# A change to a kernel

A Trainium2 kernel in raw Bass. Each change is traced through the code before it is run; then its result is given, and at the end why.

## The inputs

From the reference program:

~~~python
kernel_name = 'mk_flamingo_gated_d4_seqx_r8_96be85'
~~~

The reference program's inputs, by name, type and shape:

~~~text
x: float32 [4, 256, 256]
ctx_1024: float32 [4, 256, 128]
g_xattn: float32 [4]
g_ffn: float32 [4]
L0_xattn_Wq: float32 [128, 128]
L0_xattn_bq: float32 [128]
L0_xattn_Wk: float32 [128, 128]
L0_xattn_bk: float32 [128]
L0_ffn_gate_w: float32 [64, 256]
L0_ffn_w_gate: float32 [64, 256, 128]
L0_ffn_w_up: float32 [64, 256, 128]
L0_ffn_w_down: float32 [64, 128, 256]
L1_xattn_in_proj_w: float32 [256, 128]
L1_xattn_conv_w: float32 [256, 4]
L1_xattn_conv_b: float32 [256]
L1_xattn_x_proj_w: float32 [40, 256]
L1_xattn_dt_proj_w: float32 [256, 8]
L1_xattn_dt_proj_b: float32 [256]
L1_xattn_A_log: float32 [256, 16]
L1_xattn_D: float32 [256]
L1_ffn_A: float32 [64, 16, 256]
L1_ffn_B: float32 [64, 256, 16]
L1_ffn_W: float32 [256, 256]
L1_ffn_bias: float32 [256]
L2_xattn_Wq: float32 [256, 2048]
L2_xattn_Wk: float32 [128, 2048]
L2_xattn_Wv: float32 [128, 2048]
L2_xattn_Wo: float32 [2048, 256]
L2_xattn_gq: float32 [128]
L2_xattn_gk: float32 [128]
L2_ffn_Wr: float32 [8, 256]
L2_ffn_Wg: float32 [8, 176, 256]
L2_ffn_Wu: float32 [8, 176, 256]
L2_ffn_Wd: float32 [8, 256, 176]
L2_ffn_Wsg: float32 [352, 256]
L2_ffn_Wsu: float32 [352, 256]
L2_ffn_Wsd: float32 [256, 352]
L3_xattn_in_proj_w: float32 [256, 128]
L3_xattn_conv_w: float32 [256, 1, 4]
L3_xattn_conv_b: float32 [256]
L3_xattn_x_proj_w: float32 [40, 256]
L3_xattn_dt_proj_w: float32 [256, 8]
L3_xattn_dt_proj_b: float32 [256]
L3_xattn_A_log: float32 [256, 16]
L3_xattn_D: float32 [256]
L3_ffn_gate_w: float32 [32, 256]
L3_ffn_Wg: float32 [32, 256, 96]
L3_ffn_Wu: float32 [32, 256, 96]
L3_ffn_Wd: float32 [32, 96, 256]
L3_ffn_cWg: float32 [16, 256, 128]
L3_ffn_cWu: float32 [16, 256, 128]
L3_ffn_cWd: float32 [16, 128, 256]
~~~

## The kernel

This version passes the check below. Parts that the changes do not touch are left out, as marked.

~~~python
from contextlib import ExitStack
import concourse.bass as bass
from concourse import mybir
F32 = mybir.dt.float32
BF16 = mybir.dt.bfloat16
I32 = mybir.dt.int32
U32 = mybir.dt.uint32
ALU = mybir.AluOpType
ACT = mybir.ActivationFunctionType
AX_X = mybir.AxisListType.X
ds = bass.ds
P = 128
B, S, D = 4, 256, 256
C = 128
T = B * S
NT = T // P
HD = D // P
TPB = S // P
HALF = 512
# ... lines 20 to 22 left out
SSM_AT = 16800
ARENA = 32768
# ... lines 25 to 41 left out
def flamingo_kernel(nc, A, out):
    with ExitStack() as ctx:
        def sb(name, shape, dt=F32):
            return ctx.enter_context(nc.sbuf_tensor(name, shape, dt))
# ... lines 46 to 48 left out
        bank = [ctx.enter_context(nc.psum_tensor(f"bank{i}", [P, HALF], F32)) for i in range(8)]
# ... lines 50 to 53 left out
        ident = sb("ident", [P, P])
# ... lines 55 to 62 left out
        def area(at, *shape):
            n = 1
            for k in shape:
                n *= k
            assert at + n <= ARENA, (at, n)
            v = arena[:, at:at + n]
            if len(shape) == 2:
                v = v.rearrange("p (a b) -> p a b", a=shape[0])
            elif len(shape) == 3:
                v = v.rearrange("p (a b c) -> p a b c", a=shape[0], b=shape[1])
            return v
# ... lines 74 to 97 left out
        def prep_sp(sp):
# ... lines 99 to 105 left out
            sp.dma_start(gates[:, 0, :], A["g_xattn"].rearrange("(a n) -> a n", a=1).to_broadcast([P, LAYERS])).then_inc(s_ld_g, 16)
            sp.dma_start(gates[:, 1, :], A["g_ffn"].rearrange("(a n) -> a n", a=1).to_broadcast([P, LAYERS])).then_inc(s_ld_g, 16)
# ... lines 108 to 114 left out
        def prep_pe(pe, first, last_group):
            if first == 0:
                pe.wait_ge(s_const, 2)
            for n in range(first, last_group):
                blocks, dst = prep_groups[n]
                if n == 0:
                    pe.wait_ge(s_ld_ctx, 16)
# ... lines 122 to 128 stand in the diff
                at = 0
                for src in blocks:
                    rows = src.shape[0]
# ... lines 132 to 134 left out
        def prep_act(act, first, last_group):
            for n in range(first, last_group):
                blocks, dst = prep_groups[n]
                act.wait_ge(s_prep_t, n + 1)
                nc.scalar.copy(dst, bank[n % 2][0:dst.shape[0], 0:dst.shape[1]]).then_inc(s_prep, 1)
# ... lines 140 to 183 left out
        DI, DS, DR, DC = 256, 16, 8, 4
        HC = DI // P
        NB = 4
        GB = DS // NB
        GROUPS = B * GB * HC
        PAD = 4 + S
        bc_rows = nc.dram_tensor("bc_rows", [2, B, 2 * DS, S], F32, kind="Internal").ap()
        ssm_y = sb("ssm_y", [P, 2, B, HC, S])
        at = SSM_AT
# ... lines 193 to 202 left out
        at = ssm_tmp
# ... lines 204 to 221 left out
        s_ld_ssm = sem("s_ld_ssm")
# ... lines 223 to 240 left out
        s_ssm_sum = sem("s_ssm_sum")
# ... lines 242 to 248 stand in the diff
            ([dt_rows[:, m, c, :] for m in range(2) for c in range(HC)], dtT[:, :, :].rearrange("p a b -> p (a b)")),
        ]
        def ssm_loads_sp(sp):
            for m, name in enumerate(SSM):
# ... lines 253 to 260 left out
                    (ssm_A[:, m, :, :], A[name + "A_log"].rearrange("(c p) n -> p c n", p=P)),
# ... lines 262 to 269 stand in the diff
        def ssm_bank(i):
            return bank[4 + i]
        def ssm_in_pe(pe, m):
            if m:
                pe.wait_ge(s_ssm_y, B * HC)
                pe.wait_ge(s_f0_ye, PAIRS)
# ... lines 276 to 281 left out
        def ssm_in_act(act, m):
            if m:
                act.wait_ge(s_ssm_sum, GROUPS)
# ... lines 285 to 294 left out
        def ssm_in_dve(dve, m):
# ... lines 296 to 302 stand in the diff
            v = ssm_v[:, c, :].rearrange("p (b l) -> p b l", b=B)
# ... lines 304 to 327 left out
        def ssm_dt_act(act, m):
# ... lines 329 to 333 left out
            for c in range(HC):
                nc.scalar.activation(ssm_y[:, m, :, c, :], ssm_u[:, c, :].rearrange("p (b l) -> p b l", b=B), ACT.Copy,
                                     scale=ssm_par[:, 2, m, c:c + 1])
                for h in range(2):
                    cols = slice(h * HALF, (h + 1) * HALF)
                    act.wait_ge(s_sp_dtp, 4 * m + 2 * c + h + 1)
                    bias = ssm_par[:, 1, m, c:c + 1]
# ... lines 341 to 369 left out
        def ssm_load_sp(sp, m, b, g):
            n = m * B * GB + b * GB + g
            sp.wait_ge(s_ssm_in, HC * (n - 1))
            sp.wait_ge(s_ssm_hC, HC * (n - 1))
            if g == 0 and isinstance(b, int) and b == 0:
                sp.wait_ge(s_sp_bc, 16 * (m + 1))
                sp.wait_ge(s_sp_done, m + 1)
            for k in range(2):
                ssm_row_sp(sp, m, b, g, k)
# ... lines 379 to 395 left out
        def ssm_in_product(dve, m, b, j):
            g, c = j // HC, j % HC
            q = m * GROUPS + b * GB * HC + j
            turns = (m * B + b) * (GB // 2) + g // 2
            dve.wait_ge(s_ssm_B[g % 2], turns * 16 + 16)
            if not (isinstance(b, int) and m == 0 and b == 0 and j < 1):
                dve.wait_ge(s_ssm_h, q)
            nc.vector.tensor_tensor(ssm_in.rearrange("p (n l) -> p n l", n=NB),
                                    ssm_B[:, g % 2, :].rearrange("p (n l) -> p n l", n=NB),
                                    ssm_du[:, c, ds(b * S, S)].unsqueeze(1).to_broadcast([P, NB, S]),
                                    ALU.mult).then_inc(s_ssm_in, 1)
        def ssm_scan(dve, m, b, j):
            q = m * GROUPS + b * GB * HC + j
            dve.wait_ge(s_ssm_in, q + 1)
            dve.wait_ge(s_ssm_decay, q + 1)
            if not (isinstance(b, int) and m == 0 and b == 0 and j < 2):
                dve.wait_ge(s_ssm_hC, q - 1)
            nc.vector.tensor_tensor_scan(ssm_h[:, j % 2, :], ssm_decay[:, j % 2, :], ssm_in, 0.0,
                                         ALU.mult, ALU.add).then_inc(s_ssm_h, 1)
# ... lines 415 to 459 left out
        def ssm_out_dve(dve, m, b):
            for c in range(HC):
                dve.wait_ge(s_ssm_red, b * GB * HC + (GB - 1) * HC + c + 1)
                row = ssm_y[:, m, ds(b, 1), c, :].rearrange("p a l -> p (a l)")
                nc.vector.tensor_tensor(row, row, ssm_acc[:, c, :], ALU.add).then_inc(s_ssm_red_y, 1)
# ... lines 465 to 632 left out
        PAIRS = E0 // 2
        RING, WRING, TURN = 4, 8, 8
# ... lines 635 to 638 left out
        at = 0
# ... lines 640 to 689 left out
        s_f0_w = [sem(f"s_f0_w{r}") for r in range(WRING)]
# ... lines 691 to 716 left out
        share, spent, f0_work = sum(cost) / PAIRS, 0.0, [[] for n in range(PAIRS)]
# ... lines 718 to 916 left out
            def step(n, r, m):
                act.wait_ge(s_f0_T, n + 1)
                if n >= 2:
                    act.wait_ge(s_f0_gu, n - 1)
                nc.scalar.copy(f0_xgT[:, m, :], bank[m][:, :]).then_inc(s_f0_xgT, 1)
# ... lines 922 to 1048 left out
        l1_free = F0_W + NT * S
# ... lines 1050 to 1059 left out
        s_l1_ld = sem("s_l1_ld")
# ... lines 1061 to 1064 left out
        s_l1_mv = sem("s_l1_mv")
# ... lines 1066 to 1080 left out
        def turn_pe(pe, groups, banks, written, copied, loads={}):
            for n, (blocks, dst) in enumerate(groups):
                if n in loads:
                    (loaded, base), count = loads[n]
                    pe.wait_ge(loaded, base + count)
                if n >= 2:
                    pe.wait_ge(copied[0], copied[1] + n - 1)
                at = 0
                for src in blocks:
                    rows = src.shape[0]
                    last = nc.tensor.transpose(bank[banks[n % 2]][0:src.shape[1], at:at + rows], src, ident[0:rows, 0:rows])
                    at += rows
                last.then_inc(written[0], 1)
        def turn_act(act, groups, banks, written, copied):
            for n, (blocks, dst) in enumerate(groups):
                act.wait_ge(written[0], written[1] + n + 1)
                nc.scalar.copy(dst, bank[banks[n % 2]][0:dst.shape[0], 0:dst.shape[1]]).then_inc(copied[0], 1)
# ... lines 1098 to 1183 left out
            def add(i):
                dve.wait_ge(s_l1_out, i + 1)
                V.scalar_tensor_tensor(out=x[:, i, :], in0=bank[i % 2][:, 0:D], scalar=tanh_g[:, 1, 1:2], in1=x[:, i, :],
                                       op0=ALU.mult, op1=ALU.add).then_inc(s_l1_x, 1)
                norm_stats(dve, (i,), s_l1_x, i + 1)
# ... lines 1189 to 1210 left out
        H, HB = 16, 4
        L2_SCALE_EPS = EPS * P
        at = l1_free + 2 * AR + K1 * A1
# ... lines 1214 to 1244 left out
        s_x_wo_ld = sem("s_x_wo_ld")
        s_x_wk = [(s_f0_w[4 + r], 48 * PAIRS // WRING) for r in range(2)]
        s_x_vo = [(s_f0_w[6 + r], 48 * PAIRS // WRING) for r in range(2)]
        (s_x_K, s_x_Kc, s_x_ksq, s_x_kve, s_x_rk, s_x_khat, s_x_kt, s_x_kTc, s_x_q, s_x_qc, s_x_qsq, s_x_ss,
         s_x_qve, s_x_rq, s_x_S, s_x_top, s_x_max, s_x_exp, s_x_inv, s_x_M, s_x_Pt, s_x_PTc, s_x_O, s_x_Oc, s_x_wo,
         s_x_add) = (sem("s_x_" + n) for n in (
# ... lines 1251 to 1253 left out
        def after(eng, sem_, value):
            if not (isinstance(value, int) and value <= 0):
                if isinstance(sem_, tuple):
# ... lines 1257 to 1262 stand in the diff
            sp.dma_start(x_gqk[:, 0:1], A["L2_xattn_gq"].rearrange("(p a) -> p a", a=1)).then_inc(s_x_g, 16)
# ... lines 1264 to 1280 left out
            def head(i, k):
                h = i * HB + k
                if beyond(h + 2):
                    return
                sp.wait_ge(s_x_K, 2 * h + 2)
                load_k(h + 2, k % 2)
                sp.wait_ge(s_x_q, 2 * h + 2)
# ... lines 1288 to 1303 stand in the diff
                for p in range(2):
# ... lines 1305 to 1336 left out
            def keys_turn(g, r):
                pe.wait_ge(s_x_khat, g + 1)
                for n in range(2):
# ... lines 1340 to 1344 left out
                    for t in range(4):
                        last = nc.tensor.transpose(bank[n][:, t * P:(t + 1) * P], x_k[:, NT * r + 4 * n + t, :], ident[:, :])
                    last.then_inc(s_x_kt, 1)
            def piece(i, k, b):
# ... lines 1349 to 1354 stand in the diff
                    queries(h + 1, r, 1, turns)
                elif b == 1:
# ... lines 1357 to 1365 left out
            def scores(s, h, r, b):
                if b % 2 == 0:
                    pe.wait_ge(s_x_qc, 2 * h + b // 2 + 1)
                    pe.wait_ge(s_x_kTc, 2 * h + b // 2 + 1)
# ... lines 1370 to 1401 left out
            def step(i, k, b, ago=2):
                h = i * HB + k
                s = i * (HB * B) + (k * B + b)
                scores(s, h, k % 2, b)
                if ago >= 1:
                    turned(s - 1, (b - 1) % B)
                if ago >= 2:
                    back = b < 2
                    project_out(s - 2, h - back, (k - back) % 2, (b - 2) % B)
                piece(i, k, b)
                if ago >= 1:
                    mixed(s - 1, (b - 1) % B)
            pe.wait_ge(s_l1_mv, NT)
# ... lines 1415 to 1417 left out
# ... lines 1418 to 1433 stand in the diff
            mixed(end - 1, B - 1)
            project_out(end - 1, H - 1, (H - 1) % 2, B - 1)
        def x_act(act):
            def keys_copy(g, r, banks):
                for p in range(2):
                    act.wait_ge(s_x_K, 2 * g + p + 1)
                    after(act, s_x_kt, 2 * g - 2)
                    nc.scalar.copy(x_k[:, NT * r + 4 * p:NT * r + 4 * p + 4, :],
                                   bank[banks[p]][:, :].rearrange("p (t n) -> p t n", t=4)).then_inc(s_x_Kc, 1)
            def keys_squares(g, r, n):
                act.wait_ge(s_x_Kc, 2 * g + n + 1)
                after(act, s_x_kve, g)
                for t in range(4 * n, 4 * n + 4):
                    last = nc.scalar.activation(x_ksq[:, t, :], x_k[:, NT * r + t, :], ACT.Square,
                                                accum_out=x_kss[:, t:t + 1])
                last.then_inc(s_x_ksq, 1)
            def queries_copy(g, r, n):
                act.wait_ge(s_x_q, 2 * g + n + 1)
                after(act, s_x_S, 4 * g - (4 if n else 6))
                nc.scalar.copy(x_qT[:, r, n * HALF:(n + 1) * HALF], bank[2][:, :]).then_inc(s_x_qc, 1)
# ... lines 1454 to 1457 left out
            def wv_copy(g):
                after(act, s_x_vT, g + 1)
                after(act, s_x_M, g)
                nc.scalar.copy(x_wvT, bank[0][:, 0:P]).then_inc(s_x_vTc[0], 1)
# ... lines 1462 to 1466 left out
            def keys_turn_copy(g, r):
                if isinstance(g, int) and g == 0:
                    act.wait_ge(s_x_gqk, 1)
                for n in range(2):
                    act.wait_ge(s_x_kt, 2 * g + n + 1)
                    after(act, s_x_S, 4 * g - 4)
                    nc.scalar.activation(x_kT[:, r, n * HALF:(n + 1) * HALF], bank[n][:, :], ACT.Copy,
                                         scale=x_gqk[:, 0:1]).then_inc(s_x_kTc, 1)
            def piece(i, k, b):
# ... lines 1476 to 1481 stand in the diff
                    queries_copy(h + 1, r, 1)
                    if h >= 0 if isinstance(h, int) else True:
# ... lines 1484 to 1494 left out
            def turned_copy(s, b):
                act.wait_ge(s_x_Pt, s + 1)
                after(act, s_x_O, s - 1)
                nc.scalar.copy(x_PT[:, b % 2, :], bank[6][:, :]).then_inc(s_x_PTc, 1)
            def step(i, k, b, first=False):
# ... lines 1500 to 1504 left out
                for t in range(TPB):
                    last = nc.scalar.activation(x_P[:, b % 2, t * S:(t + 1) * S], bank[4 + b % 2][:, t * S:(t + 1) * S], ACT.Exp,
                                                bias=x_nb[:, b % 2, t:t + 1], scale=x_rq[:, k % 2, TPB * b + t:TPB * b + t + 1],
# ... lines 1508 to 1515 stand in the diff
            norm_act(act, 3)
# ... lines 1517 to 1532 stand in the diff
# ... lines 1533 to 1550 left out
            def add(s, b):
                dve.wait_ge(s_x_wo, s + 1)
                dve.wait_ge(s_x_inv, s + 1)
                after(dve, s_x_add, s)
                for t in range(TPB):
                    row = x[:, TPB * b + t, :]
                    last = V.scalar_tensor_tensor(out=row, in0=bank[3][:, t * D:(t + 1) * D], scalar=x_inv[:, b, t:t + 1], in1=row,
                                                  op0=ALU.mult, op1=ALU.add)
                last.then_inc(s_x_add, 1)
            def step(i, k, b, ago=2):
                h = i * HB + k
                s = i * (HB * B) + (k * B + b)
                par = b % 2
# ... lines 1564 to 1567 left out
                V.tensor_reduce(x_top[:, par, :], bank[4 + par][:, :].rearrange("p (t n) -> p t n", t=TPB), AX_X, ALU.max,
                                negate=True).then_inc(s_x_top, 1)
                dve.wait_ge(s_x_top, s + 1)
                for t in range(TPB):
                    last = V.tensor_scalar(x_nb[:, par, t:t + 1], x_top[:, par, t:t + 1],
                                           x_rq[:, k % 2, TPB * b + t:TPB * b + t + 1], None, ALU.mult)
# ... lines 1574 to 1605 stand in the diff
            inverse(end - 1, B - 1)
            add(end - 2, B - 2)
# ... lines 1608 to 1614 stand in the diff
# ... lines 1615 to 1625 left out
            def head(i, k, final=False):
# ... lines 1627 to 1666 stand in the diff
# ... lines 1667 to 1670 left out
        g_w = sb("g_w", [P, NT, E2])
        g_wT = ssm_y[0:E2, 0, :, :, :].rearrange(
            "p b c l -> p (b c l)")[:, 0:T]
# ... lines 1674 to 1709 stand in the diff
            while f < (e + 1) * F2:
# ... lines 1711 to 1809 stand in the diff
                last = V.max(g_best[:, i, :], g_p[:, i, :])
# ... lines 1811 to 1815 left out
            for i in range(NT):
                last = V.tensor_tensor(g_eq[:, i, :, :], iota_e[:, 0:E2].unsqueeze(1).to_broadcast([P, K2, E2]),
                                       g_idxf[:, i, 0:K2].unsqueeze(2).to_broadcast([P, K2, E2]), ALU.is_equal)
            dve_link(last)
# ... lines 1820 to 1852 stand in the diff
        TILES = T * K3 // P + E3
        assert TILES == E0 and F3S == P
        at = 0
        e_w = arena[:, at:at + E3 * HD * 2 * F3].rearrange(
            "p (e h n) -> p e h n", e=E3, h=HD); at += E3 * HD * 2 * F3
        e_cw = arena[:, at:at + E3S * HD * 2 * F3S].rearrange("p (e h n) -> p e h n", e=E3S, h=HD); at += E3S * HD * 2 * F3S
        e_wd = area(at, E3, D); at += E3 * D
        e_cwd = area(at, E3S, D); at += E3S * D
# ... lines 1861 to 1904 left out
        s_e_xg = [(s, 2 * 16 * PAIRS // RING) for s in s_f0_xg] + [(sem(f"s_e_xg{r}"), 0) for r in range(4, XR)]
        s_e_T, s_e_xgT, s_e_gu, s_e_sg, s_e_mul, s_e_Ht, s_e_d, s_e_ye = (
            (s, PAIRS) for s in (s_f0_T, s_f0_xgT, s_f0_gu, s_f0_sg, s_f0_h, s_f0_act, s_f0_d, s_f0_ye))
        s_e_hTc = (s_x_O, H * B)
        s_e_st = [(sem(f"s_e_st{r}"), 0) for r in range(4)]
# ... lines 1910 to 1925 stand in the diff
# ... lines 1926 to 2042 left out
            def step(t, k, turns):
                if k == 0:
                    read.clear()
                if not (static(t) and t + 1 >= TILES):
                    turn(t + 1, (k + 1) % XR, turns + (k + 1) // XR)
                if not (static(t) and t >= TILES):
                    gate_up(t, k % 4, k)
                if not (static(t) and not 0 <= t - 1 < TILES):
                    h_turn(t - 1, (k - 1) % 4)
                if not (static(t) and t < 2):
                    down(t - 2, (k - 2) % 4, k - 2)
# ... lines 2054 to 2088 left out
            def step(t, k, turns):
                if not (static(t) and t + 1 >= TILES):
                    xgT_copy(t + 1, (k + 1) % 4)
                if not (static(t) and t >= TILES):
                    silu(t, k % 4)
                if not (static(t) and not 0 <= t - 1 < TILES):
                    hT_copy(t - 1, (k - 1) % 4)
# ... lines 2096 to 2186 left out
            def step(t, k, turns):
                if not (static(t) and t >= TILES):
                    mult(t, k % 4)
                if not (static(t) and t < 2):
                    evict(t - 2, (k - 2) % 4, turns * (XR // 4) + (k - 2) // 4)
# ... lines 2192 to 2204 left out
        dve_link, pool_link, act_link = Link(nc.vector, s_dve), Link(nc.gpsimd, s_pool), Link(nc.scalar, s_act)
# ... lines 2206 to 2216 left out
        def _(pool):
# ... lines 2218 to 2224 left out
            l1_pool(pool)
# ... lines 2226 to 2231 stand in the diff
        def _(act):
# ... lines 2233 to 2272 left out
def kernel(**inputs):
# ... lines 2274 to 2284 left out
    for i, (shape, dtype) in enumerate(_OUTS):
        dt = _mybir.dt.from_np(_np.dtype(dtype))
        outs.append(nc.dram_tensor(f"out_{i}_dram", shape, dt, kind="ExternalOutput").ap())
# ... lines 2288 to 2290 left out
~~~

## The check

Each version is built for the chip and then run in the instruction-level simulator with its race detector on. The run must end, and the outputs must be finite and agree with the reference within bounds. A version can fail by a data race, a semaphore race, a deadlock, NaN or inf, wrong values, a read of memory that it has not written, or a refusal by the build. The simulator fills memory that was never written with NaN and refuses most reads of bytes that still belong to an earlier tile.

## Change 1, to the kernel above

~~~diff
--- before.py
+++ after.py
@@ -122,7 +122,7 @@
                 if n == 2:
                     pe.wait_ge(s_ld_w0, 16 * N_W0)
                 if n == 4:
-                    pe.wait_ge(s_ld_ssm, 16 * 16)
+                    pe.wait_ge(s_ld_ssm, 16 * 18)
                     pe.wait_ge(s_yT, NT // 2)
                 if n >= 2:
                     pe.wait_ge(s_prep, n - 1)
@@ -242,7 +242,13 @@
         s_ssm_y = sem("s_ssm_y")
         s_ssm_red = sem("s_ssm_red")
         s_ssm_red_y = sem("s_ssm_red_y")
+        g_wr = sb("g_wr", [8, D])
+        e_gw = sb("e_gw", [32, D])
+        g_wrT = sb("g_wrT", [P, HD, 8])
+        e_gwT = sb("e_gwT", [P, HD, 32])
         prep_groups += [
+            ([g_wr[:, h * P:(h + 1) * P] for h in range(HD)], g_wrT[:, :, :].rearrange("p h e -> p (h e)")),
+            ([e_gw[:, h * P:(h + 1) * P] for h in range(HD)], e_gwT[:, :, :].rearrange("p h e -> p (h e)")),
             ([win_rows[:, m, c, :] for m in range(2) for c in range(HC)], winT[:, :, :].rearrange("p a b -> p (a b)")),
             ([xp_rows[:, m, c * P:(c + 1) * P] for m in range(2) for c in range(HC)],
              xpT[:, :, :].rearrange("p a b -> p (a b)")),
@@ -262,8 +268,10 @@
                 ]
                 for dst, src in loads:
                     sp.dma_start(dst, src).then_inc(s_ld_ssm, 16)
+            sp.dma_start(g_wr[:, :], A["L2_ffn_Wr"]).then_inc(s_ld_ssm, 16)
+            sp.dma_start(e_gw[:, :], A["L3_ffn_gate_w"]).then_inc(s_ld_ssm, 16)
         def ssm_A_act(act):
-            act.wait_ge(s_ld_ssm, 16 * 16)
+            act.wait_ge(s_ld_ssm, 16 * 18)
             flat = ssm_A[:, :, :, :].rearrange("p m c n -> p (m c n)")
             act_link(nc.scalar.activation(flat, flat, ACT.Exp))
             nc.scalar.mul(flat, flat, -1.0).then_inc(s_A, 1)
@@ -296,7 +304,7 @@
             if m:
                 dve.wait_ge(s_ssm_sum, GROUPS)
             else:
-                dve.wait_ge(s_ld_ssm, 16 * 16)
+                dve.wait_ge(s_ld_ssm, 16 * 18)
             dve_link(nc.vector.memset(ssm_pad[:, :, 0:DC - 1], 0.0))
         def ssm_conv_dve(dve, m, c, taps):
             dve.wait_ge(s_sp_pad, 4 * m + 2 * c + 2)
@@ -1257,6 +1265,8 @@
                     eng.wait_ge(sem_[0], sem_[1] + value)
                 else:
                     eng.wait_ge(sem_, value)
+        def x_group(h):
+            return divmod(h, GB * HC)
         def beyond(g):
             return isinstance(g, int) and g >= H
         def x_sp(sp):
@@ -1288,16 +1298,13 @@
                 load_q(h + 2, k % 2)
                 sp.wait_ge(s_x_M, h + 1)
                 load_vo(h + 2, k % 2)
-            for k in range(HB):
-                ssm_load_sp(sp, 1, 0, k)
-                head(0, k)
-            with sp.Fori(1, H // HB - 1) as i:
-                for k in range(HB):
-                    ssm_load_sp(sp, 1, i, k)
-                    head(i, k)
-            for k in range(HB):
-                ssm_load_sp(sp, 1, B - 1, k)
-                head(H // HB - 1, k)
+            for g in range(3):
+                g_load_sp(sp, g)
+            for h in range(H):
+                if h % HC == 0:
+                    b, j = x_group(h)
+                    ssm_load_sp(sp, 1, b, j // HC)
+                head(h // HB, h % HB)
         def x_pe(pe):
             def keys(g, r, banks, turns):
                 after(pe, s_x_wk[r], turns * 16 + 16)
@@ -1349,6 +1356,10 @@
                 h = i * HB + k
                 r, turns = (k + 1) % 2, i * (HB // 2) + (k + 1) // 2
                 if beyond(h + 1):
+                    if b == 0:
+                        pe.wait_ge(s_x_kTc, 2 * H)
+                    if b < 3:
+                        g_turn_pe(pe, b, (0, 1))
                     return
                 if b == 0:
                     wv_turn(h + 1, r, turns)
@@ -1418,16 +1429,9 @@
             queries(0, 0, 0, 0)
             for b in range(B):
                 piece(0, -1, b)
-            for k in range(HB):
+            for h in range(H):
                 for b in range(B):
-                    step(0, k, b, ago=k * B + b)
-            with pe.Fori(1, H // HB - 1) as i:
-                for k in range(HB):
-                    for b in range(B):
-                        step(i, k, b)
-            for k in range(HB):
-                for b in range(B):
-                    step(H // HB - 1, k, b)
+                    step(h // HB, h % HB, b, ago=min(h * B + b, 2))
             end = H * B
             turned(end - 1, B - 1)
             project_out(end - 2, H - 1, (H - 1) % 2, B - 2)
@@ -1476,6 +1480,8 @@
                 h = i * HB + k
                 r = (k + 1) % 2
                 if beyond(h + 1):
+                    if b < 3:
+                        g_turn_act(act, b, (0, 1))
                     return
                 if b == 0:
                     wv_copy(h + 1)
@@ -1508,8 +1514,8 @@
                                                 accum_out=x_sum[:, b, t:t + 1])
                 last.then_inc(s_x_exp, 1)
                 piece(i, k, b)
-                if b % 2 == 0:
-                    ssm_act(act, 1, i, 2 * k + b // 2)
+                if b == 1:
+                    ssm_act(act, 1, *x_group(i * HB + k))
             keys_copy(0, 0, (4, 5))
             keys_squares(0, 0, 0)
             keys_squares(0, 0, 1)
@@ -1517,16 +1523,9 @@
             queries_copy(0, 0, 0)
             for b in range(B):
                 piece(0, -1, b)
-            for k in range(HB):
+            for h in range(H):
                 for b in range(B):
-                    step(0, k, b, first=(k == 0 and b == 0))
-            with act.Fori(1, H // HB - 1) as i:
-                for k in range(HB):
-                    for b in range(B):
-                        step(i, k, b)
-            for k in range(HB):
-                for b in range(B):
-                    step(H // HB - 1, k, b)
+                    step(h // HB, h % HB, b, first=(h == 0 and b == 0))
             turned_copy(H * B - 1, B - 1)
         def x_dve(dve):
             V = nc.vector
@@ -1574,32 +1573,25 @@
                 last.then_inc(s_x_max, 1)
                 if ago >= 1:
                     inverse(s - 1, (b - 1) % B)
-                if par:
-                    ssm_scan(dve, 1, i, 2 * k + b // 2)
-                else:
-                    ssm_in_product(dve, 1, i, 2 * k + b // 2)
+                if b == 2:
+                    ssm_in_product(dve, 1, *x_group(h))
+                elif b == 3:
+                    ssm_scan(dve, 1, *x_group(h))
                 if ago >= 2:
                     add(s - 2, (b - 2) % B)
                 if b == 1 and not beyond(h + 1):
                     krms(h + 1)
                 if b == 2 and not beyond(h + 1):
                     qrms(h + 1)
-                if b == 1 and k == 0 and not (isinstance(i, int) and i == 0):
-                    ssm_out_dve(dve, 1, i - 1)
+                if b == 1 and h and x_group(h)[1] == 0:
+                    ssm_out_dve(dve, 1, x_group(h)[0] - 1)
                 if ago >= 1:
                     mixed_copy(s - 1, (b - 1) % B)
             krms(0)
             qrms(0)
-            for k in range(HB):
+            for h in range(H):
                 for b in range(B):
-                    step(0, k, b, ago=k * B + b)
-            with dve.Fori(1, H // HB - 1) as i:
-                for k in range(HB):
-                    for b in range(B):
-                        step(i, k, b)
-            for k in range(HB):
-                for b in range(B):
-                    step(H // HB - 1, k, b)
+                    step(h // HB, h % HB, b, ago=min(h * B + b, 2))
             end = H * B
             norm_stats(dve, range(0, TPB), s_x_add, end - 3)
             norm_stats(dve, range(TPB, 2 * TPB), s_x_add, end - 2)
@@ -1608,7 +1600,6 @@
             norm_stats(dve, range(2 * TPB, 3 * TPB), s_x_add, end - 1)
             mixed_copy(end - 1, B - 1)
             add(end - 1, B - 1)
-            ssm_out_dve(dve, 1, B - 1)
             norm_stats(dve, range(3 * TPB, 4 * TPB), s_x_add, end)
         def x_pool(pool):
             def krms(g, r):
@@ -1627,40 +1618,24 @@
                 h = i * HB + k
                 if not final:
                     krms(h + 1, (k + 1) % 2)
-                ssm_out_pool(pool, 1, i, 2 * k)
-                if not final:
                     qrms(h + 1, (k + 1) % 2)
-                ssm_out_pool(pool, 1, i, 2 * k + 1)
+                ssm_out_pool(pool, 1, *x_group(h))
             krms(0, 0)
             qrms(0, 0)
-            for k in range(HB):
-                head(0, k)
-            with pool.Fori(1, H // HB - 1) as i:
-                for k in range(HB):
-                    head(i, k)
-            for k in range(HB):
-                head(H // HB - 1, k, final=(k == HB - 1))
+            for h in range(H):
+                head(h // HB, h % HB, final=(h == H - 1))
         E2, F2, FS2, K2 = 8, 176, 352, 2
         RC = E2 * F2 // P
         g_rows = [P] * RC + [min(P, FS2 - i * P) for i in range(-(-FS2 // P))]
         GC = len(g_rows)
-        at = 0
-        g_gT = area(at, GC * D); at += GC * D
-        g_uT = area(at, GC * D); at += GC * D
-        g_dT = area(at, GC, D); at += GC * D
-        g_wbc = area(at, RC, T); at += RC * T
-        g_raw = ARENA - (2 * GC * D + HD * (E2 * F2 + FS2))
-        assert at <= g_raw and SSM_AT <= g_raw
-        g_raw_g = area(g_raw, GC, D)
-        g_raw_u = area(g_raw + GC * D, GC, D)
-        g_raw_d = area(g_raw + 2 * GC * D, HD, E2 * F2 + FS2)
-        g_sg = area(g_raw, 2, HALF)
-        g_m = area(g_raw + 2 * HALF, HALF)
-        g_hT = area(g_raw + 3 * HALF, 4, HALF)
-        g_wr = sb("g_wr", [E2, D])
-        e_gw = sb("e_gw", [32, D])
-        e_gwT = sb("e_gwT", [P, HD, 32])
-        g_wrT = sb("g_wrT", [P, HD, E2])
+        g_T = area(0, 3, 3 * D)
+        g_raw = area(l1_free, 3, 3 * D)
+        at = l1_free + 3 * 3 * D
+        g_wbc = area(at, 3, T); at += 3 * T
+        g_sg = area(at, 2, HALF); at += 2 * HALF
+        g_m = area(at, HALF); at += HALF
+        g_hT = area(at, 4, HALF); at += 4 * HALF
+        assert 3 * 3 * D <= 3 * NT * P and at <= SSM_AT
         g_p = sb("g_p", [P, NT, E2])
         g_top = sb("g_top", [P, NT])
         g_sum = sb("g_sum", [P, NT])
@@ -1674,36 +1649,22 @@
         w_rows = nc.dram_tensor("w_rows", [E2, T], F32, kind="Internal").ap()
         def wait(eng, signal, value):
             eng.wait_ge(signal[0], signal[1] + value)
-        s_g_ld = (s_l1_ld, 16 * 6)
         s_g_pt = (s_l1_pt, len(l1_groups))
         s_g_prep = (s_l1_prep, len(l1_groups))
         s_g_logit = (s_l1_vec, NT)
+        s_g_exp = (s_l1_mv, NT)
         s_g_top = (s_l1_sq, NT)
-        s_g_exp = (s_l1_mv, NT)
         s_g_w = (s_l1_v, NT)
         s_g_wt = (s_l1_Pt, NT)
         s_g_wT = (s_l1_PT, NT)
         s_g_rows = (s_x_g, 48)
-        s_g_bc = (s_x_wo_ld, 0)
-        s_g_bc0 = (s_f0_w[3], 48 * PAIRS // WRING)
-        FEW = 2
         s_g_gu = (s_l1_P, NT)
         s_g_sg = (s_x_ksq, 2 * H)
         s_g_h = (s_x_Kc, 2 * H)
         s_g_d = (s_l1_out, NT)
         s_g_x = (s_l1_x, NT)
-        s_g_ldg, s_g_ldu, s_g_ldd = ((s_f0_w[r], 48 * PAIRS // WRING) for r in range(3))
-        g_groups = [([g_wr[:, h * P:(h + 1) * P] for h in range(HD)], g_wrT[:, :, :].rearrange("p h e -> p (h e)"))]
-        g_groups.append(([e_gw[:, h * P:(h + 1) * P] for h in range(HD)], e_gwT[:, :, :].rearrange("p h e -> p (h e)")))
-        for raw, dst in ((g_raw_g, g_gT), (g_raw_u, g_uT)):
-            for c in range(0, GC, 2):
-                cols = sum(HD * g_rows[k] for k in (c, c + 1))
-                g_groups.append(([raw[0:g_rows[k], k, h * P:(h + 1) * P] for k in (c, c + 1) for h in range(HD)],
-                                 dst[:, c * D:c * D + cols]))
-        for cs in [(c, c + 1) for c in range(0, GC - 2, 2)] + [(GC - 2,), (GC - 1,)]:
-            rows = g_rows[cs[0]]
-            g_groups.append(([g_raw_d[:, jh, c * P:c * P + rows] for c in cs for jh in range(HD)],
-                             g_dT[0:rows, cs[0]:cs[-1] + 1, :].rearrange("p c n -> p (c n)")))
+        s_g_raw = [(s_f0_w[r], 48 * PAIRS // WRING) for r in range(3)]
+        s_g_bc = [(s_f0_w[3], 48 * PAIRS // WRING), (s_x_wo_ld, 0), (s_f0_w[4], 48 * PAIRS // WRING + 16 * H // 2)]
         g_spans = []
         for e in range(E2):
             f = e * F2
@@ -1711,99 +1672,179 @@
                 stop = min((f // P + 1) * P, (e + 1) * F2)
                 g_spans.append((f // P, f % P, stop - f // P * P, e))
                 f = stop
+        SH = GC - RC
+        g_order = list(range(RC, GC)) + list(range(RC))
+        g_steps = [(n, k) for n in range(2) for k in range(SH)] + [(n, k) for k in range(SH, GC) for n in range(2)]
+        STEPS = 2 * GC
+        def g_spans_of(c):
+            return [s[1:] for s in g_spans if s[0] == c]
+        def g_raw_count(k):
+            return sum(2 + max(1, len(g_spans_of(g_order[j]))) for j in range(k % 3, k + 1, 3))
+        def g_bc_count(m):
+            return sum(len(g_spans_of(j)) for j in range(m % 3, m + 1, 3))
+        def g_turn_at(k):
+            return k + 1 if k < 6 else 2 * k - 4
+        def g_load_sp(sp, k):
+            c, r = g_order[k], k % 3
+            rows, loaded = g_rows[c], s_g_raw[r][0]
+            raw = g_raw[:, r, :]
+            for w, kind in enumerate("gu"):
+                if c < RC:
+                    src = A["L2_ffn_W" + kind].rearrange("e f d -> (e f) d")[c * P:(c + 1) * P, :]
+                else:
+                    src = A["L2_ffn_Ws" + kind][(c - RC) * P:(c - RC) * P + rows, :]
+                sp.dma_start(raw[0:rows, w * D:(w + 1) * D], src).then_inc(loaded, 16)
+            raw_d = raw[:, 2 * D:3 * D].rearrange("p (h f) -> p h f", h=HD)
+            if c >= RC:
+                src = A["L2_ffn_Wsd"].rearrange("(h p) f -> p h f", p=P)[:, :, (c - RC) * P:(c - RC) * P + rows]
+                sp.dma_start(raw_d[:, :, 0:rows], src).then_inc(loaded, 16)
+            for p0, p1, e in g_spans_of(c):
+                f0 = c * P + p0 - e * F2
+                src = A["L2_ffn_Wd"].rearrange("e (h p) f -> p h e f", p=P)[:, :, e, f0:f0 + p1 - p0]
+                sp.dma_start(raw_d[:, :, p0:p1], src).then_inc(loaded, 16)
+        def g_turn_pe(pe, k, banks):
+            r, rows = k % 3, g_rows[g_order[k]]
+            wait(pe, s_g_raw[r], 16 * g_raw_count(k))
+            if k:
+                wait(pe, s_g_prep, k)
+            for j in range(4):
+                nc.tensor.transpose(bank[banks[0]][:, j * rows:(j + 1) * rows],
+                                    g_raw[0:rows, r, j * P:(j + 1) * P], ident[0:rows, 0:rows])
+            for j in range(HD):
+                last = nc.tensor.transpose(bank[banks[1]][0:rows, j * P:(j + 1) * P],
+                                           g_raw[:, r, 2 * D + j * P:2 * D + j * P + rows], ident[:, :])
+            last.then_inc(s_g_pt[0], 1)
+        def g_turn_act(act, k, banks):
+            r, rows = k % 3, g_rows[g_order[k]]
+            wait(act, s_g_pt, k + 1)
+            nc.scalar.copy(g_T[:, r, 0:4 * rows], bank[banks[0]][:, 0:4 * rows])
+            nc.scalar.copy(g_T[0:rows, r, 2 * D:3 * D], bank[banks[1]][0:rows, 0:D]).then_inc(s_g_prep[0], 1)
+        XG = H
+        g_work = [[] for t in range(STEPS)]
+        pending = [(what, q) for q in range(XG, GROUPS) for what in ("product", "scan")]
+        for t in range(1, STEPS):
+            share = 2 if t < 2 * SH else (2, 1, 1)[(t - 2 * SH) % 3]
+            g_work[t], pending = pending[:share], pending[share:]
+        assert not pending
+        g_last = max(t for t in range(STEPS) if g_work[t])
+        def g_group(q):
+            return divmod(q, GB * HC)
         def g_sp(sp):
-            sp.wait_ge(s_ssm_red_y, B * HC)
-            pad = FS2 // P * P
-            sp.dma_start(g_wr[:, :], A["L2_ffn_Wr"]).then_inc(s_g_ld[0], 16)
-            sp.dma_start(e_gw[:, :], A["L3_ffn_gate_w"]).then_inc(s_g_ld[0], 16)
-            for dst, name, shared, loaded in ((g_raw_g, "Wg", "Wsg", s_g_ldg), (g_raw_u, "Wu", "Wsu", s_g_ldu)):
-                sp.dma_start(dst[:, 0:RC, :], A["L2_ffn_" + name].rearrange("e f d -> (e f) d").rearrange(
-                    "(c p) d -> p c d", p=P)).then_inc(loaded[0], 16)
-                sp.dma_start(dst[:, RC:GC - 1, :], A["L2_ffn_" + shared][0:pad, :].rearrange("(c p) d -> p c d", p=P)
-                             ).then_inc(loaded[0], 16)
-                sp.dma_start(dst[0:FS2 - pad, GC - 1, :], A["L2_ffn_" + shared][pad:FS2, :]).then_inc(loaded[0], 16)
-            for jh in range(HD):
-                sp.dma_start(g_raw_d[:, jh, 0:E2 * F2].rearrange("p (e f) -> p e f", e=E2),
-                             A["L2_ffn_Wd"].rearrange("e (h p) f -> p h e f", p=P)[:, jh, :, :]).then_inc(s_g_ldd[0], 16)
-            sp.dma_start(g_raw_d[:, :, E2 * F2:], A["L2_ffn_Wsd"].rearrange("(h p) f -> p h f", p=P)).then_inc(s_g_ldd[0], 16)
+            for k in range(3, 6):
+                wait(sp, s_g_pt, k - 2)
+                g_load_sp(sp, k)
+            scans = [q for t in range(STEPS) for what, q in g_work[t] if what == "product" and q % HC == 0]
+            at = {q: t for t in range(STEPS) for what, q in g_work[t] if what == "product"}
+            def scan_loads(t):
+                while scans and at[scans[0]] <= t + 4:
+                    b, j = g_group(scans.pop(0))
+                    ssm_load_sp(sp, 1, b, j // HC)
+            scan_loads(0)
             wait(sp, s_g_wT, 2)
             sp.dma_start(w_rows, g_wT[:, :]).then_inc(s_g_rows[0], 16)
             wait(sp, s_g_rows, 16)
-            for c, p0, p1, e in g_spans:
-                sp.dma_start(g_wbc[p0:p1, c, :], w_rows[e:e + 1, :].to_broadcast([p1 - p0, T])
-                             ).then_inc((s_g_bc0 if c < FEW else s_g_bc)[0], 16)
-        g_steps = [(n, c) for n in range(2) for c in list(range(RC, GC)) + list(range(RC))]
+            def rows_load(m):
+                r = m % 3
+                for p0, p1, e in g_spans_of(m):
+                    sp.dma_start(g_wbc[p0:p1, r, :], w_rows[e:e + 1, :].to_broadcast([p1 - p0, T])
+                                 ).then_inc(s_g_bc[r][0], 16)
+            for m in range(3):
+                rows_load(m)
+            for t in range(SH, STEPS):
+                scan_loads(t)
+                for k in range(6, GC):
+                    if g_turn_at(k - 3) == t:
+                        wait(sp, s_g_pt, k - 2)
+                        g_load_sp(sp, k)
+                m, odd = divmod(t - 2 * SH - 2 * 3, 2)
+                if m >= 0 and not odd and m + 3 < RC:
+                    wait(sp, s_g_h, 2 * SH + 2 * m + 2)
+                    rows_load(m + 3)
+                if t == g_last + 1:
+                    e_early_sp(sp)
         def g_pe(pe):
-            turn_pe(pe, g_groups, (4, 5), s_g_pt, s_g_prep,
-                    {0: (s_g_ld, 16 * 2), 2: (s_g_ldg, 16 * 3), 2 + GC // 2: (s_g_ldu, 16 * 3), 2 + GC: (s_g_ldd, 16 * 3)})
+            wait(pe, s_g_prep, 3)
             norm_pe(pe, 5, 4)
             pe.wait_ge(s_yT, 5 * NT // 2)
-            wait(pe, s_g_prep, len(g_groups))
             for i in range(NT):
                 for h in range(HD):
                     last = nc.tensor.matmul(bank[6][:, i * E2:(i + 1) * E2], yT[:, h, i * P:(i + 1) * P], g_wrT[:, h, :],
                                             start=(h == 0), stop=(h == HD - 1))
             last.then_inc(s_g_logit[0], 1)
             def gate_up(t):
-                n, c = g_steps[t]
-                rows = g_rows[c]
+                n, k = g_steps[t]
+                rows = g_rows[g_order[k]]
+                wait(pe, s_g_prep, max(k + 1, *(j + 1 for j in range(GC) if j < SH or g_turn_at(j) <= t - 2)))
                 if t >= 2:
                     wait(pe, s_g_h, t - 1)
-                for w, wt in enumerate((g_gT, g_uT)):
+                for w in range(2):
                     for h in range(HD):
-                        last = nc.tensor.matmul(bank[2 * (t % 2) + w][0:rows, :], wt[:, c * D + h * rows:c * D + (h + 1) * rows],
+                        at = (2 * w + h) * rows
+                        last = nc.tensor.matmul(bank[2 * (t % 2) + w][0:rows, :], g_T[:, k % 3, at:at + rows],
                                                 yT[:, h, n * HALF:(n + 1) * HALF], start=(h == 0), stop=(h == HD - 1))
                 last.then_inc(s_g_gu[0], 1)
             def down(t):
-                n, c = g_steps[t]
-                rows = g_rows[c]
+                n, k = g_steps[t]
+                rows = g_rows[g_order[k]]
                 wait(pe, s_g_h, t + 1)
                 for i in range(NT // 2):
                     last = nc.tensor.matmul(bank[4 + 2 * n + i // 2][:, i % 2 * D:(i % 2 + 1) * D],
-                                            g_hT[0:rows, t % 4, i * P:(i + 1) * P], g_dT[0:rows, c, :],
-                                            start=(t % GC == 0 and i % 2 == 0), stop=(t % GC == GC - 1),
+                                            g_hT[0:rows, t % 4, i * P:(i + 1) * P], g_T[0:rows, k % 3, 2 * D:3 * D],
+                                            start=(k == 0 and i % 2 == 0), stop=(k == GC - 1),
                                             skip_group_check=True)
                 last.then_inc(s_g_d[0], 1)
             gate_up(0)
-            wait(pe, s_g_w, 1)
-            for q in range(2):
-                for i in range(4):
-                    last = nc.tensor.transpose(bank[6 + q][0:E2, i * P:(i + 1) * P], g_w[:, 4 * q + i, :], ident[:, :])
-            last.then_inc(s_g_wt[0], 1)
-            gate_up(1)
-            for t in range(2 * GC):
-                if t == GC:
+            for t in range(STEPS):
+                if t + 1 < STEPS:
+                    gate_up(t + 1)
+                for k in range(SH, GC):
+                    if g_turn_at(k) == t:
+                        wait(pe, s_g_h, t + 1)
+                        g_turn_pe(pe, k, (2 * (t % 2), 2 * (t % 2) + 1))
+                if t == SH:
                     wait(pe, s_g_wT, 2)
-                if t + 1 < 2 * GC and t:
-                    gate_up(t + 1)
                 down(t)
+                if t == SH - 1:
+                    wait(pe, s_g_w, 1)
+                    for q in range(2):
+                        for i in range(4):
+                            last = nc.tensor.transpose(bank[6 + q][0:E2, i * P:(i + 1) * P], g_w[:, 4 * q + i, :], ident[:, :])
+                    last.then_inc(s_g_wt[0], 1)
         def g_act(act):
-            act.wait_ge(s_x_add, H * B)
-            turn_act(act, g_groups, (4, 5), s_g_pt, s_g_prep)
             norm_act(act, 4)
             wait(act, s_g_top, 1)
-            for i in range(NT):
-                last = nc.scalar.activation(g_p[:, i, :], bank[6][:, i * E2:(i + 1) * E2], ACT.Exp,
-                                            bias=g_top[:, i:i + 1], accum_out=g_sum[:, i:i + 1])
-            last.then_inc(s_g_exp[0], 1)
-            for t in range(2 * GC):
-                if t == 1:
-                    wait(act, s_g_wt, 1)
-                    for q in range(2):
-                        nc.scalar.copy(g_wT[:, q * HALF:(q + 1) * HALF], bank[6 + q][0:E2, :]).then_inc(s_g_wT[0], 1)
-                rows = g_rows[g_steps[t][1]]
+            nc.scalar.activation(g_p[:, :, :], g_p[:, :, :], ACT.Exp).then_inc(s_g_exp[0], 1)
+            for t in range(STEPS):
+                rows = g_rows[g_order[g_steps[t][1]]]
                 wait(act, s_g_gu, t + 1)
                 if t >= 2:
                     wait(act, s_g_h, t - 1)
                 nc.scalar.activation(g_sg[0:rows, t % 2, :], bank[2 * (t % 2)][0:rows, :], ACT.Silu).then_inc(s_g_sg[0], 1)
+                for k in range(SH, GC):
+                    if g_turn_at(k) == t - 1:
+                        g_turn_act(act, k, (2 * ((t - 1) % 2), 2 * ((t - 1) % 2) + 1))
+                if t == SH:
+                    wait(act, s_g_wt, 1)
+                    for q in range(2):
+                        nc.scalar.copy(g_wT[:, q * HALF:(q + 1) * HALF], bank[6 + q][0:E2, :]).then_inc(s_g_wT[0], 1)
+                for what, q in (g_work[t + 1] if t + 1 < STEPS else []):
+                    if what == "product":
+                        ssm_act(act, 1, *g_group(q))
+        def g_pool(pool):
+            for q in range(XG, GROUPS):
+                ssm_out_pool(pool, 1, *g_group(q))
         def g_dve(dve):
             V = nc.vector
             dve.wait_ge(s_x_add, H * B)
             norm_dve(dve, 5)
             wait(dve, s_g_logit, 1)
-            V.tensor_reduce(g_top[:, :], bank[6][:, 0:NT * E2].rearrange("p (i e) -> p i e", i=NT), AX_X, ALU.max,
-                            negate=True).then_inc(s_g_top[0], 1)
+            logits = bank[6][:, 0:NT * E2].rearrange("p (i e) -> p i e", i=NT)
+            dve_link(V.tensor_reduce(g_top[:, :], logits, AX_X, ALU.max))
+            V.tensor_tensor(g_p[:, :, :], logits, g_top[:, :].unsqueeze(2).to_broadcast([P, NT, E2]),
+                            ALU.subtract).then_inc(s_g_top[0], 1)
+            ssm_out_dve(dve, 1, g_group(XG)[0] - 1)
             wait(dve, s_g_exp, 1)
+            dve_link(V.tensor_reduce(g_sum[:, :], g_p[:, :, :], AX_X, ALU.add))
             dve_link(V.reciprocal(g_sum[:, :], g_sum[:, :]))
             dve_link(V.tensor_tensor(g_p[:, :, :], g_p[:, :, :], g_sum[:, :].unsqueeze(2).to_broadcast([P, NT, E2]), ALU.mult))
             for i in range(NT):
@@ -1820,33 +1861,40 @@
             dve_link(V.tensor_tensor(g_w[:, :, :], g_eq[:, :, 0, :], g_eq[:, :, 1, :], ALU.add))
             V.tensor_tensor(g_w[:, :, :], g_w[:, :, :], g_p[:, :, :], ALU.mult).then_inc(s_g_w[0], 1)
             def add(n):
-                wait(dve, s_g_d, GC * (n + 1))
+                wait(dve, s_g_d, STEPS - 1 + n)
                 for i in range(2):
                     rows = x[:, 4 * n + 2 * i:4 * n + 2 * i + 2, :].rearrange("p a n -> p (a n)")
                     V.scalar_tensor_tensor(out=rows, in0=bank[4 + 2 * n + i][:, :], scalar=tanh_g[:, 1, 2:3], in1=rows,
                                            op0=ALU.mult, op1=ALU.add).then_inc(s_g_x[0], 1)
                 norm_stats(dve, range(4 * n, 4 * n + 4), s_g_x[0], s_g_x[1] + 2 * n + 2)
-            for t in range(2 * GC):
-                n, c = g_steps[t]
-                rows = g_rows[c]
+            for t in range(STEPS):
+                n, k = g_steps[t]
+                rows = g_rows[g_order[k]]
                 wait(dve, s_g_sg, t + 1)
                 if t >= 4:
                     wait(dve, s_g_d, t - 3)
                 if t:
                     wait(dve, s_g_h, t)
                 h = g_hT[0:rows, t % 4, :]
-                if c >= RC:
+                if k < SH:
                     V.tensor_tensor(h, g_sg[0:rows, t % 2, :], bank[2 * (t % 2) + 1][0:rows, :], ALU.mult).then_inc(s_g_h[0], 1)
                 else:
-                    few = len([s for s in g_spans if s[0] < FEW])
-                    if t == GC - RC:
-                        wait(dve, s_g_bc0, 16 * few)
-                    if t == GC - RC + FEW:
-                        wait(dve, s_g_bc, 16 * (len(g_spans) - few))
+                    m = k - SH
+                    if n == 0:
+                        wait(dve, s_g_bc[m % 3], 16 * g_bc_count(m))
                     dve_link(V.tensor_tensor(g_m, g_sg[:, t % 2, :], bank[2 * (t % 2) + 1][:, :], ALU.mult))
-                    V.tensor_tensor(h, g_m, g_wbc[:, c, n * HALF:(n + 1) * HALF], ALU.mult).then_inc(s_g_h[0], 1)
-                if t == GC:
-                    add(0)
+                    V.tensor_tensor(h, g_m, g_wbc[:, m % 3, n * HALF:(n + 1) * HALF], ALU.mult).then_inc(s_g_h[0], 1)
+                for what, q in g_work[t]:
+                    if what == "product":
+                        ssm_in_product(dve, 1, *g_group(q))
+                    else:
+                        ssm_scan(dve, 1, *g_group(q))
+                    b, j = g_group(q)
+                    if what == "scan" and j == HC - 1 and b > g_group(XG)[0]:
+                        ssm_out_dve(dve, 1, b - 1)
+                if t == g_last + 2:
+                    ssm_out_dve(dve, 1, B - 1)
+            add(0)
             add(1)
         E3, F3, K3, GROUP3 = 32, 96, 4, 2
         E3S, F3S, SMALL = E3 // GROUP3, 128, 0.05
@@ -1910,16 +1958,22 @@
         s_e_ld = (s_x_w[0], 16 * H // 2)
         s_e_more = [(s, 16 * SUMS) for s in s_f0_more]
         s_e_x = (s_f0_x, B)
-        EL = 10
+        EL = 14
+        E_EARLY = -(-(SSM_AT - E3 * HD * 2 * F3) // (HD * 2 * F3S))
+        def e_load_sp(sp, dst, n, name, first, last):
+            for w, kind in enumerate("gu"):
+                src = A["L3_ffn_" + name + kind].rearrange("e (h p) i -> p h e i", p=P)
+                for h in range(HD):
+                    sp.dma_start(dst[:, first:last, h, w * n:(w + 1) * n], src[:, h, first:last, :]).then_inc(s_e_ld[0], 16)
+        def e_early_sp(sp):
+            sp.wait_ge(s_ssm_red_y, B * HC)
+            sp.dma_start(e_wd[0:F3, :, :], A["L3_ffn_Wd"].rearrange("e i n -> i e n")).then_inc(s_e_ld[0], 16)
+            sp.dma_start(e_cwd, A["L3_ffn_cWd"].rearrange("e i n -> i e n")).then_inc(s_e_ld[0], 16)
+            e_load_sp(sp, e_cw, F3S, "cW", E_EARLY, E3S)
         def e_sp(sp):
             wait(sp, s_g_x, 4)
-            for dst, n, name in ((e_w, F3, "W"), (e_cw, F3S, "cW")):
-                for w, kind in enumerate("gu"):
-                    src = A["L3_ffn_" + name + kind].rearrange("e (h p) i -> p h e i", p=P)
-                    for h in range(HD):
-                        sp.dma_start(dst[:, :, h, w * n:(w + 1) * n], src[:, h, :, :]).then_inc(s_e_ld[0], 16)
-            sp.dma_start(e_wd[0:F3, :, :], A["L3_ffn_Wd"].rearrange("e i n -> i e n")).then_inc(s_e_ld[0], 16)
-            sp.dma_start(e_cwd, A["L3_ffn_cWd"].rearrange("e i n -> i e n")).then_inc(s_e_ld[0], 16)
+            e_load_sp(sp, e_w, F3, "W", 0, E3)
+            e_load_sp(sp, e_cw, F3S, "cW", 0, E_EARLY)
             sp.wait_ge(s_z_x, 2 * B)
             sp.dma_start(e_sums[0][0:T, :].rearrange("(i p) d -> p i d", p=P), x[:, :, :]).then_inc(s_e_init[0], 16)
             sp.wait_ge(s_y, 8 * NT)
@@ -2226,6 +2280,7 @@
             norm_pool(pool, 4)
             x_pool(pool)
             norm_pool(pool, 5)
+            g_pool(pool)
             norm_pool(pool, 6)
             e_pool(pool)
         @block.scalar
~~~

### Trace

1. The hunks in order.
 - `prep_pe` n==4, `ssm_A_act` and `ssm_in_dve` wait for 16*18 on `s_ld_ssm`. `g_wr`/`e_gw` become two prep groups and two more loads.
 - The x stage is unrolled. It runs one ssm group per head (16 groups), `g_load_sp` 0..2 at the start, and `g_turn` 0..2 on banks 0,1 in the last head.
 - The g weight and row buffers shrink to rings of 3: `g_T` at 0, `g_raw` at `l1_free`, then `g_wbc`; `g_sg`, `g_m`, `g_hT` follow it.
 - The g stage carries ssm groups 16..31. The softmax is split between DVE and ACT.
 - `e_early_sp` loads part of the layer 3 weights, and EL becomes 14.

2. Prep. Two DMAs of 16 are added to `s_ld_ssm`, and all three printed waits become 288. `g_wr` [8,256] gives two transposes [128,8] into columns 0..15; `e_gw` gives 64 columns. The destinations are [128,16] and [128,64]. Two extra groups keep the `bank[n % 2]` parity. The producers precede the `n == 4` wait. Waits on `s_prep` inside `ssm_in_pe` are left out.

3. Constants. RC = 8*176/128 = 11; the shared rows are 128, 128, 96; GC = 14, SH = 3, STEPS = 28. GROUPS = 4*4*2 = 32, H = 16.

4. Do the turns in the last head hit live banks? For h=15, `beyond(16)` holds, so PE waits `s_x_kTc` 32, which means ACT has copied both key banks 0 and 1. The printed users of the others are queries 2, `add` 3, scores 4/5 and turned 6. Each further turn waits `s_g_prep` k, so the ACT copies of the prior turn are done. In the same step ACT waits `s_g_pt` k+1, which PE issues before `mixed`; no cycle forms.
 `g_T` takes arena 0..2304, under the assert's 3*NT*P = 3072. The name layout there is not printed; the assert ties it to a key region whose last PE read precedes `s_x_kTc` 32.

5. The `g_raw` ring. Slots are 768 wide. Chunk 0 (c=11) has loads g, u, d: 3 increments, and `g_raw_count(0)` = 2+max(1,0) = 3. For c=0 the span is (0,128,e0): one d load, 3. For c=1: 128..176 and 176..256, two spans, 4, and the count gives 2+2.
 Load k waits `s_g_pt` k-2, the turn of k-3, which itself waited the slot's full count. So no wait on a slot can be met by a later load. The Trainium skill's DMA page asks for one semaphore per in-flight slot, and the code keeps that.
 The first three loads go out at the start of x; the L1 buffers at `l1_free` and the sp waits before them lie in lines left out.

6. The `g_T` ring. Steps 0..5 are (0,0),(0,1),(0,2),(1,0),(1,1),(1,2); then step 2k, 2k+1 for k ≥ 3.
 - Turn 3 at t=4 rewrites slot 0, last used by `down(3)`, issued in trip 3.
 - Turn 4 at t=5 rewrites slot 1, last `down(4)`; turn 5 at t=6 follows `down(5)`.
 - Turn 6 at t=8 follows `down(7)`; turn 13 at t=22 reuses slot 1 after k=10's `down(21)`.
 The skill's TensorE page says matmuls complete in program order, so `s_g_pt` covers those reads.
 Turn banks are 2*(t%2), +1. PE waits `s_g_h` t+1, so silu and the DVE product have read them; `gate_up(t+1)` is on the other pair. `gate_up(t+2)` waits for `s_g_prep` of every j with `g_turn_at(j) <= t`. That closes the bank overlap.

7. Can ACT deadlock? In trip t it does silu(t), then the turn of t-1, which PE issues after `gate_up(t)`, waiting `s_g_h` t. DVE step t-1 needs `s_g_sg` t, done in the prior ACT trip. No cycle.
 The `g_wT` copies at ACT t=3 wait for PE transposes at the end of trip 2, after `s_g_w`. PE waits `s_g_wT` 2 before `down(3)`, the first write of banks 6,7 for n=1. Logits in bank 6 have by then been read by DVE.

8. ssm work. 32 items: t=1..5 take 10, t=6..20 take 20 (2,1,1 by five), t=21 takes 2; `g_last` = 21.
 - Load q=16 has n=24 and waits `s_ssm_in` 46, met by x heads.
 - q=18 waits 48, the end of x.
 - q=20 (at t=5) is issued in sp trip 3 and waits 50, products at t=1,2.
 - q=22 waits 52, products at t=3,4, and is needed at t=7.
 Does sp hold back something DVE needs? `g_raw` 6 is needed for turn 6 at t=8, and its load comes at sp trip 4; fine.
 ACT issues `ssm_act` for q one trip ahead. Scan q-2 is always an earlier DVE item.

9. Outputs. `ssm_out_dve` b=0 at h=8; b=1 before step 0; b=2 after scan 25; b=3 at t=23. Scan 25 needs `s_ssm_hC` only through group 23, so a pool stalled on the accumulator at group 24 cannot block it. Pool runs 16..31 in order before `norm_pool(6)`.

10. `g_wbc`. rows 0..2 load first; row m+3 waits `s_g_h` 6+2m+2, both steps of row m. At t=12+2m this precedes its use at step 12+2m. The last is m=7, row 10, t=26. DVE waits `g_bc_count(m)` in full, and reloads start only after that wait and use. Base `s_f0_w[4]` + 16*8 matches eight x loads.

11. e early. `e_cw` starts at 12288; E_EARLY = ceil(4512/512) = 9, so the first early byte is float 16896 ≥ 16800. The g buffers end at or below `SSM_AT` by assert. `e_early_sp` at sp trip 22 waits `s_ssm_red_y` 8, given at DVE t=23. Row 8 is issued before it in that trip, and row 9 is first needed at t=24. No hang. DMAs: 2+4+4+4 = 14 = EL. `e_w` waits `s_g_x` 4, after every g read.

12. Softmax and adds. `logits` is the one PSUM input of the subtract; ACT's exp in place follows `s_g_top`, and the sum follows `s_g_exp`. `add(0)` waits `s_g_d` 27, step 26 being the last of n=0; `add(1)` waits 28. `start` falls on k==0 once per bank, so the other half overwrites cleared bits, as the skill's PSUM page states.

13. No printed line leaves a fault. The riskiest new accesses are the early `g_raw` loads, whose first-use order rests on unprinted sp waits, and the turn copies into banks shared with gate/up. The latter close on `wait(pe, s_g_h, t + 1)` and the `s_g_prep` maximum. The forecast is a pass, with a race at `l1_free` as the residual risk.

Verdict before the run: it passes the check (chance of passing: 68 in 100).

### Result

The version deadlocked.

~~~text
DeadlockException: Deadlock detected!
simulate(): machine quiescent with 10 timeline(s) still parked — deadlock:
  Core 0: DVE waits for SP, SP waits for DVE.
  The program has branches, so an instruction said to be still to come may never run.
  Core 0: DVE is stuck at I-7499 (TensorTensor, kernel.py:1885): s_f0_w3 (Sem170) is 208 and must be >= 224. SP I-536 (DMACopy, kernel.py:1749) would add 16, but comes 7 instructions after I-527, where SP is stuck; 4 more instructions would add to it.
  Core 0: SP is stuck at I-527 (EventSemaphore, just before kernel.py:390): s_ssm_in (Sem133) is 57 and must be >= 58. DVE I-7504 (TensorTensor, kernel.py:411) would add 1, but comes 3 instructions after I-7499, where DVE is stuck; 6 more instructions would add to it.
  Core 0: PE is stuck at I-11744 (EventSemaphore, just before kernel.py:1711): s_x_Kc (Sem217) is 44 and must be >= 45. DVE I-7501 (TensorTensor, kernel.py:1886) would add 1, but comes 1 instruction after I-7499, where DVE is stuck; 15 more instructions would add to it.
  Core 0: ACT is stuck at I-4450 (TensorCopy, kernel.py:1720): s_l1_pt (Sem199) is 17 and must be >= 18. PE I-11750 (Matmult, kernel.py:1714) would add 1, bu
~~~

## Trying a fix

DVE stands at step 12, whose weights are row 3: `s_f0_w3` holds 192 + 16 for row 0 and needs 224. SP, in its trip 12, stands in `scan_loads(12)`: the product of group 28 falls on step 16, so its load goes out there with n = 30 and waits `s_ssm_in` 58, the product of group 25. That product is in step 12, behind the row wait. `rows_load(3)` comes later in the same trip, so the change's order inside the loop of `g_sp` closes the cycle. `g_load_sp(sp, 11)` also stands before it and waits for turn 8, which PE issues only after `s_g_h` 13, again step 12; loads 12 and 13 do the same at 14 and 16. The row must precede both; its own wait asks only for step 7. The message is cut in the ACT line.

~~~diff
--- before.py
+++ after.py
@@ -1752,4 +1752,8 @@
                 rows_load(m)
             for t in range(SH, STEPS):
+                m, odd = divmod(t - 2 * SH - 2 * 3, 2)
+                if m >= 0 and not odd and m + 3 < RC:
+                    wait(sp, s_g_h, 2 * SH + 2 * m + 2)
+                    rows_load(m + 3)
                 scan_loads(t)
                 for k in range(6, GC):
@@ -1757,8 +1761,4 @@
                         wait(sp, s_g_pt, k - 2)
                         g_load_sp(sp, k)
-                m, odd = divmod(t - 2 * SH - 2 * 3, 2)
-                if m >= 0 and not odd and m + 3 < RC:
-                    wait(sp, s_g_h, 2 * SH + 2 * m + 2)
-                    rows_load(m + 3)
                 if t == g_last + 1:
                     e_early_sp(sp)
~~~

Row m+3 now goes out before any SP wait that needs step 12+2m. Walking the later trips: group 30's load at 15 waits for step 15, the raw loads at 14 and 16 wait for steps 14 and 16, and `e_early_sp` at 22 follows row 8. No wait reaches past a missing row, and no count or buffer changes. The remaining risk is a race or wrong value that the deadlock hid, in the early loads or the layer 3 part. Chance of passing: 77 in 100.

The patched version passed the check.

The run confirms that the reordered trips reach the end with right outputs and no race; the patched version was not run on a chip. The patch cures the fault: it adds no wait and drops none, and rings, counts and lookahead stay. Only the issue order inside a trip changes: in trips 12, 14 and 16 rows 3, 4 and 5 now go ahead of that trip's scan and raw loads. The later row trips, 18 to 26, hold no such load, so their order stays as it was. That the raw loads alone would also block was derived from the code, not run. No printed line shows another place to mend.

## Why change 1 failed

The deciding rule is in the code: each stream issues in order and stops at its wait, so a load is held back by every wait in front of it, related or not. The Trainium skill's architecture overview gives each engine its own instruction stream, synchronized only through semaphores, so a chip would be expected to hang too (not run).

Before the change, `g_wbc` held all RC rows. `g_sp` first waited for the finished ssm outputs, and after `w_rows` was written it issued every row load with no wait in between.

The trace in hindsight. Step 8 asked the right question, "Does sp hold back something DVE needs?", but answered it only for `g_raw` 6 and the ssm loads 16 to 22. Load 28 waits 58 in trip 12 and load 30 waits 60 in trip 15; neither was counted.

Step 10 wrote "At t=12+2m this precedes its use at step 12+2m". That assumes that an SP trip numbered t runs before DVE step t, and it leaves out what stands ahead of `rows_load(m + 3)` in the same trip: `scan_loads(t)` and the raw load. Listing each trip's waits in order, with the DVE step that satisfies each, would have shown both.

Load 30 was not a further case: trip 15 needs product 27 of t=15, and row 4, needed at t=14, stands in trip 14. The raw loads were: with `scan_loads(t)` alone moved back, trip 12 would still have stopped at `g_load_sp(sp, 11)`, and trip 14 has the same shape with load 12 ahead of row 4.

Step 13's "No printed line leaves a fault" was false, since every line of the cycle is printed, and it named a race at `l1_free` as the residual risk. Neither run reported one.

To carry over. When one DMA-issuing stream interleaves prefetches that wait on a consumer's progress with loads which that consumer needs, list every trip's waits in order and check that no wait needs a consumer step that is blocked on a load issued later in the same stream.
